# Graph aggregation pipeline: regrouping the per-tile steps of selection, attention terms and scores across PE, ScalarE and VectorE, with the loop split adjusted

A Trainium2 kernel in raw Bass, reviewed for correctness before it was run.

## The reference

~~~python
import numpy as np
import jax
import jax.numpy as jnp
def _softmax(x, axis=-1):
    return jax.nn.softmax(x, axis=axis)
def _gelu(x):
    return jax.nn.gelu(x, approximate=True)
def _silu(x):
    return jax.nn.silu(x)
def _sigmoid(x):
    return jax.nn.sigmoid(x)
def _layernorm(x, axis=-1, eps=1e-05):
    m = jnp.mean(x, axis=axis, keepdims=True)
    v = jnp.var(x, axis=axis, keepdims=True)
    return (x - m) / jnp.sqrt(v + eps)
def _scatter_add(tgt, idx, src, axis=0):
    return tgt.at[idx].add(src)
def _segment_sum(src, seg, n):
    return jax.ops.segment_sum(src, seg, n)
kernel_name = 'mk_gnn_ffn_d1_gnn_r64_79c2c3'
def setup_inputs(seed: int=0):
    np.random.seed(seed)
    _w = jnp.asarray
    def _rec_inputs():
        import jax
        import jax.numpy as jnp
        _gk = jax.random.key(seed)
        x = -8.776e-05 + 1 * jax.random.normal(jax.random.fold_in(_gk, 1), (20000, 256), jnp.float32)
        src = jax.random.randint(jax.random.fold_in(_gk, 2), (10000,), 0, 20000, jnp.int32)
        dst = jax.random.randint(jax.random.fold_in(_gk, 3), (10000,), 0, 20000, jnp.int32)
        _o = jnp.argsort(dst, stable=True)
        src = src[_o]
        dst = dst[_o]
        return (x, src, dst)
    x, src, dst = _rec_inputs()
    def _L0_gnn_setup():
        import jax, jax.numpy as jnp
        import numpy as np
        N = 20000
        E = 5000
        IN = 256
        HID = 512
        OUT = 256
        H = 4
        C1 = HID // 2 // H
        NEG_SLOPE = 0.2
        def gat_conv(x, src, dst, W, a_s, a_d, b, heads, ch):
            h = (x @ W).reshape(-1, heads, ch)
            al_s = jnp.einsum('nhc,hc->nh', h, a_s)
            al_d = jnp.einsum('nhc,hc->nh', h, a_d)
            e = jax.nn.leaky_relu(al_s[src] + al_d[dst], NEG_SLOPE)
            m = jax.ops.segment_max(e, dst, num_segments=N)
            ex = jnp.exp(e - m[dst])
            denom = jax.ops.segment_sum(ex, dst, num_segments=N)
            alpha = ex / denom[dst]
            out = jax.ops.segment_sum(alpha[:, :, None] * h[src], dst, num_segments=N)
            return out.reshape(-1, heads * ch) + b
        key = jax.random.key(seed)
        ks = jax.random.split(key, 10)
        s = 0.1
        return {'x': jax.random.normal(ks[0], (N, IN), jnp.float32), 'edge_index': jax.random.randint(ks[1], (2, E), 0, N, dtype=jnp.int64), 'W1': jax.random.normal(ks[2], (IN, H * C1), jnp.float32) * s, 'att_src1': jax.random.normal(ks[3], (H, C1), jnp.float32) * s, 'att_dst1': jax.random.normal(ks[4], (H, C1), jnp.float32) * s, 'b1': jax.random.normal(ks[5], (H * C1,), jnp.float32) * s, 'W2': jax.random.normal(ks[6], (H * C1, OUT), jnp.float32) * s, 'att_src2': jax.random.normal(ks[7], (1, OUT), jnp.float32) * s, 'att_dst2': jax.random.normal(ks[8], (1, OUT), jnp.float32) * s, 'b2': jax.random.normal(ks[9], (OUT,), jnp.float32) * s}
    _L0_gnn_all = _L0_gnn_setup()
    _L0_gnn_in = {k: v for k, v in _L0_gnn_all.items() if k in ('W1', 'att_src1', 'att_dst1', 'b1', 'W2', 'att_src2', 'att_dst2', 'b2')}
    del _L0_gnn_all
    def _L0_ffn_setup():
        import jax, jax.numpy as jnp
        import numpy as np
        BN_EPS = 0.001
        def _bn(h, g, b, m, v):
            return g * (h - m) * jax.lax.rsqrt(v + BN_EPS) + b
        key = jax.random.key(seed)
        ks = jax.random.split(key, 8)
        B, F, Df = (256, 64, 256)
        E, H, D = (8, 256, 256)
        s1 = 1.0 / np.sqrt(Df)
        s2 = 1.0 / np.sqrt(H)
        return {'x': jax.random.normal(ks[0], (B, F, Df), jnp.float32), 'Wr': jax.random.normal(ks[1], (Df, E), jnp.float32) * s1, 'br': jnp.zeros((E,), jnp.float32), 'W1': jax.random.normal(ks[2], (E, Df, H), jnp.float32) * s1, 'b1': jnp.zeros((E, H), jnp.float32), 'g1': jnp.ones((E, H), jnp.float32), 'be1': jnp.zeros((E, H), jnp.float32), 'm1': jnp.zeros((E, H), jnp.float32), 'v1': jnp.ones((E, H), jnp.float32), 'W2': jax.random.normal(ks[3], (E, H, H), jnp.float32) * s2, 'b2': jnp.zeros((E, H), jnp.float32), 'g2': jnp.ones((E, H), jnp.float32), 'be2': jnp.zeros((E, H), jnp.float32), 'm2': jnp.zeros((E, H), jnp.float32), 'v2': jnp.ones((E, H), jnp.float32), 'Wo': jax.random.normal(ks[4], (E, H, D), jnp.float32) * s2, 'bo': jnp.zeros((E, D), jnp.float32)}
    _L0_ffn_all = _L0_ffn_setup()
    _L0_ffn_in = {k: v for k, v in _L0_ffn_all.items() if k in ('Wr', 'br', 'W1', 'b1', 'g1', 'be1', 'm1', 'v1', 'W2', 'b2', 'g2', 'be2', 'm2', 'v2', 'Wo', 'bo')}
    del _L0_ffn_all
    return {'x': x, 'src': src, 'dst': dst, 'L0_gnn_W1': _L0_gnn_in['W1'], 'L0_gnn_att_src1': _L0_gnn_in['att_src1'], 'L0_gnn_att_dst1': _L0_gnn_in['att_dst1'], 'L0_gnn_b1': _L0_gnn_in['b1'], 'L0_gnn_W2': _L0_gnn_in['W2'], 'L0_gnn_att_src2': _L0_gnn_in['att_src2'], 'L0_gnn_att_dst2': _L0_gnn_in['att_dst2'], 'L0_gnn_b2': _L0_gnn_in['b2'], 'L0_ffn_Wr': _L0_ffn_in['Wr'], 'L0_ffn_br': _L0_ffn_in['br'], 'L0_ffn_W1': _L0_ffn_in['W1'], 'L0_ffn_b1': _L0_ffn_in['b1'], 'L0_ffn_g1': _L0_ffn_in['g1'], 'L0_ffn_be1': _L0_ffn_in['be1'], 'L0_ffn_m1': _L0_ffn_in['m1'], 'L0_ffn_v1': _L0_ffn_in['v1'], 'L0_ffn_W2': _L0_ffn_in['W2'], 'L0_ffn_b2': _L0_ffn_in['b2'], 'L0_ffn_g2': _L0_ffn_in['g2'], 'L0_ffn_be2': _L0_ffn_in['be2'], 'L0_ffn_m2': _L0_ffn_in['m2'], 'L0_ffn_v2': _L0_ffn_in['v2'], 'L0_ffn_Wo': _L0_ffn_in['Wo'], 'L0_ffn_bo': _L0_ffn_in['bo']}
def reference(x, src, dst, L0_gnn_W1, L0_gnn_att_src1, L0_gnn_att_dst1, L0_gnn_b1, L0_gnn_W2, L0_gnn_att_src2, L0_gnn_att_dst2, L0_gnn_b2, L0_ffn_Wr, L0_ffn_br, L0_ffn_W1, L0_ffn_b1, L0_ffn_g1, L0_ffn_be1, L0_ffn_m1, L0_ffn_v1, L0_ffn_W2, L0_ffn_b2, L0_ffn_g2, L0_ffn_be2, L0_ffn_m2, L0_ffn_v2, L0_ffn_Wo, L0_ffn_bo):
    import jax
    import jax.numpy as jnp
    def _L0_gnn_ref(x, edge_index, W1, att_src1, att_dst1, b1, W2, att_src2, att_dst2, b2):
        import jax, jax.numpy as jnp
        import numpy as np
        N = 20000
        E = 5000
        IN = 256
        HID = 512
        OUT = 256
        H = 4
        C1 = HID // 2 // H
        NEG_SLOPE = 0.2
        def gat_conv(x, src, dst, W, a_s, a_d, b, heads, ch):
            h = (x @ W).reshape(-1, heads, ch)
            al_s = jnp.einsum('nhc,hc->nh', h, a_s)
            al_d = jnp.einsum('nhc,hc->nh', h, a_d)
            e = jax.nn.leaky_relu(al_s[src] + al_d[dst], NEG_SLOPE)
            m = jax.ops.segment_max(e, dst, num_segments=N)
            ex = jnp.exp(e - m[dst])
            denom = jax.ops.segment_sum(ex, dst, num_segments=N)
            alpha = ex / denom[dst]
            out = jax.ops.segment_sum(alpha[:, :, None] * h[src], dst, num_segments=N)
            return out.reshape(-1, heads * ch) + b
        loop = jnp.arange(N, dtype=edge_index.dtype)
        src = jnp.concatenate([edge_index[0], loop])
        dst = jnp.concatenate([edge_index[1], loop])
        h1 = jax.nn.relu(gat_conv(x, src, dst, W1, att_src1, att_dst1, b1, H, C1))
        return gat_conv(h1, src, dst, W2, att_src2, att_dst2, b2, 1, OUT)
    def _L0_ffn_ref(x, Wr, br, W1, b1, g1, be1, m1, v1, W2, b2, g2, be2, m2, v2, Wo, bo):
        import jax, jax.numpy as jnp
        import numpy as np
        BN_EPS = 0.001
        def _bn(h, g, b, m, v):
            return g * (h - m) * jax.lax.rsqrt(v + BN_EPS) + b
        feat = jnp.mean(x, axis=0)
        w = jax.nn.softmax(feat @ Wr + br, axis=-1)
        h = jnp.einsum('bfd,edh->bfeh', x, W1) + b1
        h = jax.nn.relu(_bn(h, g1, be1, m1, v1))
        h = jnp.einsum('bfeh,ehk->bfek', h, W2) + b2
        h = jax.nn.relu(_bn(h, g2, be2, m2, v2))
        y = jnp.einsum('bfeh,ehd->bfed', h, Wo) + bo
        return jnp.einsum('bfed,fe->bfd', y, w)
    edge_index = jnp.stack([src, dst])
    x = x + _L0_gnn_ref(_layernorm(x, axis=-1), edge_index, L0_gnn_W1, L0_gnn_att_src1, L0_gnn_att_dst1, L0_gnn_b1, L0_gnn_W2, L0_gnn_att_src2, L0_gnn_att_dst2, L0_gnn_b2)
    x = x + _L0_ffn_ref(_layernorm(x, axis=-1)[None], L0_ffn_Wr, L0_ffn_br, L0_ffn_W1, L0_ffn_b1, L0_ffn_g1, L0_ffn_be1, L0_ffn_m1, L0_ffn_v1, L0_ffn_W2, L0_ffn_b2, L0_ffn_g2, L0_ffn_be2, L0_ffn_m2, L0_ffn_v2, L0_ffn_Wo, L0_ffn_bo)[0]
    return x
_drawn_inputs = setup_inputs
def setup_inputs(seed=0):
    import zlib
    import numpy as np
    out = dict(_drawn_inputs(seed))
    spreads = {'L0_ffn_br': (0.0, 0.497),
     'L0_ffn_b1': (0.0, 0.63),
     'L0_ffn_g1': (1.0, 0.6),
     'L0_ffn_be1': (0.0, 0.648),
     'L0_ffn_m1': (0.0, 0.644),
     'L0_ffn_v1': (1.0, 0.6),
     'L0_ffn_b2': (0.0, 0.446),
     'L0_ffn_g2': (1.0, 0.589),
     'L0_ffn_be2': (0.0, 0.471),
     'L0_ffn_m2': (0.0, 0.454),
     'L0_ffn_v2': (1.0, 0.6),
     'L0_ffn_bo': (0.0, 0.328)}
    factors = {}
    for name, (base, spread) in spreads.items():
        noise = np.random.default_rng([zlib.crc32(name.encode()), seed]).standard_normal(out[name].shape)
        drawn = base * np.exp(spread * noise) if base else spread * noise
        out[name] = jnp.asarray(drawn.astype(out[name].dtype))
    for name, factor in factors.items():
        out[name] = (out[name] * factor).astype(out[name].dtype)
    return out
~~~

## The kernel before

This version passed the check below.

Parts that the change does not touch are left out, as marked.

~~~python
import numpy as np
import concourse.bass as bass
from concourse import mybir
from contextlib import ExitStack
F32 = mybir.dt.float32
F32R = mybir.dt.float32r
BF16 = mybir.dt.bfloat16
I32 = mybir.dt.int32
ALU = mybir.AluOpType
ACT = mybir.ActivationFunctionType
AX = mybir.AxisListType
P = 128
LN_EPS = 1e-5
BN_EPS = 1e-3
SLOPE = 0.2
BIG = 3e38
NOWHERE = 1 << 20
TILE = 128
GROUP = 8
SUPER = 4
def ring(eng, count, front, back, slots=2):
    front(0, 0, 0)
    for i in range(slots):
        front(i + 1, (i + 1) % slots, (i + 1) // slots)
        back(i, i, 0)
    turns = (count - 1) // slots
    if turns > 1:
        with eng.Fori(1, turns) as k:
            for q in range(slots):
                front(slots * k + q + 1, (q + 1) % slots, k + (q + 1) // slots)
                back(slots * k + q, q, k)
    for i in range(slots * turns, count):
        if i + 1 < count:
            front(i + 1, (i + 1) % slots, (i + 1) // slots)
# ... lines 35 to 61 left out
def gnn_ffn(nc, x, src, dst, W1, as1, ad1, b1, W2, as2, ad2, b2, Wr, br,
            fW1, fb1, g1, be1, m1, v1, fW2, fb2, g2, be2, m2, v2, Wo, bo, out):
    N, D = x.shape
    E = src.shape[0]
    HEADS, CH = as1.shape
    HID = HEADS * CH
    NE, _, FH = fW1.shape
    KD = D // P
    KH = FH // P
    SROWS = P * SUPER
    NSUPER = -(-N // SROWS)
    TAIL = N - (NSUPER - 1) * SROWS
    NT = NSUPER * SROWS // TILE
    NG = NT // GROUP
    NPAD = NT * TILE
    EROWS = 125
    ECOLS = E // EROWS
# ... lines 79 to 82 left out
    def dram(name, shape, dt=F32):
        return nc.dram_tensor(name, shape, dt, kind="Internal").ap()
# ... lines 85 to 90 left out
    def sem(name, ctx=top):
        return ctx.enter_context(nc.semaphore(name))
    def sb(ctx, name, shape, dt=F32):
        return ctx.enter_context(nc.sbuf_tensor(name, shape, dt))
    def ps(ctx, name, shape, dt=F32):
        return ctx.enter_context(nc.psum_tensor(name, shape, dt))
# ... lines 97 to 127 left out
def phase_edges_and_layer1(v):
    nc, sem, sb, ps = v["nc"], v["sem"], v["sb"], v["ps"]
    N, D, E, HEADS, CH, HID, NE, FH = (v[n] for n in ("N", "D", "E", "HEADS", "CH", "HID", "NE", "FH"))
    KD, KH, NSUPER, TAIL, NT, EROWS, ECOLS, NPAD = (v[n] for n in ("KD", "KH", "NSUPER", "TAIL", "NT", "EROWS", "ECOLS", "NPAD"))
# ... lines 132 to 137 left out
    HCOLS = W1COLS
    with ExitStack() as ctx:
        S = lambda name: sem("a_" + name, ctx)
# ... lines 141 to 159 left out
        KHID = HID // P
# ... lines 161 to 403 left out
def phase_edge_by_edge(v, layer):
    nc, sem, sb = v["nc"], v["sem"], v["sb"]
    E, NT = v["E"], v["NT"]
    H = v["HEADS"] if layer == 1 else 1
    F = v["HID"] if layer == 1 else v["D"]
    COLS = v["W1COLS"] if layer == 1 else v["W2COLS"]
    C = F // H
# ... lines 411 to 413 left out
    with ExitStack() as ctx:
        S = lambda name: sem(f"s{layer}_" + name, ctx)
        T = lambda name, shape, dt=F32: sb(ctx, f"s{layer}_" + name, shape, dt)
# ... lines 417 to 451 left out
                    sp.dma_start(st[:], state[bass.ds(d, 1), 0:2 * H].rearrange("p (s h) -> p s h", s=2)).then_inc(rows_loaded, 16)
                    sp.wait_ge(row_ready, e + 1)
                    sp.dma_start(table[bass.ds(d, 1), :], row[:]).then_inc(rows_stored, 16)
                    sp.dma_start(state[bass.ds(d, 1), 0:2 * H].rearrange("p (s h) -> p s h", s=2), st[:]).then_inc(rows_stored, 16)
                    sp.wait_ge(rows_stored, 32 * e + 32)
                    sp.sem_inc(passed, 1)
        @block.scalar
        def _(act):
            with act.If(act.value_load(bad_i[0:1, 0:1], min_val=0, max_val=1) > 0):
                with act.Fori(0, E) as e:
                    act.wait_ge(df_ready, e + 1)
                    nc.scalar.activation(ex[:], df[:], ACT.Exp).then_inc(ex_ready, 1)
        @block.vector
        def _(dve):
            with dve.If(dve.value_load(bad_i[0:1, 0:1], min_val=0, max_val=1) > 0):
                init = Chain(dve, dve_chain, 1)
                with dve.Fori(0, NT) as t:
                    init.round(t)
                    dve.wait_ge(parts_loaded, 16 * t + 16)
                    init.link(nc.vector.tensor_tensor(first[:, 0], parts[:, 0], parts[:, 1], ALU.add))
                    nc.vector.scalar_tensor_tensor(out=first[:, 0], in0=first[:, 0], scalar=SLOPE, in1=first[:, 0],
                                                   op0=ALU.mult, op1=ALU.max)
                    nc.vector.memset(first[:, 1], 1.0).then_inc(first_ready, 1)
                chain = Chain(dve, dve_edge, 9)
                with dve.Fori(0, E) as e:
                    chain.round(e)
                    heads = lambda t: t[:, 0:F].rearrange("p (h c) -> p h c", h=H)
                    wide = lambda t: t.unsqueeze(2).broadcast_to([1, H, C])
                    dve.wait_ge(rows_loaded, 48 * e + 48)
                    chain.link(nc.vector.tensor_tensor(score[:], src_row[:, F:F + H], row[:, F + H:F + 2 * H], ALU.add))
                    chain.link(nc.vector.scalar_tensor_tensor(out=score[:], in0=score[:], scalar=SLOPE, in1=score[:],
                                                              op0=ALU.mult, op1=ALU.max))
                    chain.link(nc.vector.tensor_tensor(top[:], st[:, 0], score[:], ALU.max))
                    nc.vector.tensor_tensor(df[:, 0], st[:, 0], top[:], ALU.subtract)
                    nc.vector.tensor_tensor(df[:, 1], score[:], top[:], ALU.subtract).then_inc(df_ready, 1)
                    dve.wait_ge(ex_ready, e + 1)
                    chain.link(nc.vector.tensor_tensor(w[:, 0], st[:, 1], ex[:, 0], ALU.mult))
                    chain.link(nc.vector.tensor_tensor(st[:, 1], w[:, 0], ex[:, 1], ALU.add))
                    chain.link(nc.vector.tensor_scalar(st[:, 0], top[:], 1.0, None, ALU.mult))
                    chain.link(nc.vector.reciprocal(inv[:], st[:, 1]))
                    nc.vector.tensor_tensor(w[:, 0], w[:, 0], inv[:], ALU.mult)
                    chain.link(nc.vector.tensor_tensor(w[:, 1], ex[:, 1], inv[:], ALU.mult))
                    nc.vector.tensor_tensor(heads(add), heads(src_row), wide(w[:, 1]), ALU.mult)
                    chain.link(nc.vector.tensor_tensor(heads(row), heads(row), wide(w[:, 0]), ALU.mult))
                    nc.vector.tensor_tensor(row[:, 0:F], row[:, 0:F], add[:], ALU.add).then_inc(row_ready, 1)
                    chain.close()
def phase_aggregate(v, layer):
    nc, sem, sb, ps = v["nc"], v["sem"], v["sb"], v["ps"]
    N, D, NG = (v[n] for n in ("N", "D", "NG"))
    H = v["HEADS"] if layer == 1 else 1
    F = v["HID"] if layer == 1 else D
    COLS = v["W1COLS"] if layer == 1 else v["W2COLS"]
    C = F // H
    table = v["h1_table"] if layer == 1 else v["h2_table"]
    ident, iota_row, windows, place = v["ident"], v["iota_row"], v["windows"], v["place"]
    KF = F // P
    R = GROUP * H
    ROWS = GROUP * TILE
    SLOTS = 3
    OC = v["W2COLS"] if layer == 1 else D
    AD, ROW, MAX, NEW, SUM = 0, 2 * R, 2 * R + 2 * P, 3 * R + 2 * P, 4 * R + 2 * P
    assert SUM + 2 * R <= 512
    with ExitStack() as ctx:
        S = lambda name: sem(f"g{layer}_" + name, ctx)
        T = lambda name, shape, dt=F32: sb(ctx, f"g{layer}_" + name, shape, dt)
        sources = [T(f"sources{b}", [P, GROUP], I32) for b in range(SLOTS)]
        gat = [T(f"gat{b}", [P, GROUP, COLS]) for b in range(SLOTS)]
        own = [T(f"own{b}", [P, GROUP, COLS]) for b in range(SLOTS)]
        sel = [T(f"sel{b}", [P, GROUP, TILE]) for b in range(SLOTS)]
        selT = T("selT", [P, GROUP, P])
        ad = T("ad", [P, GROUP, 2, H])
        sc = T("sc", [P, 2, GROUP, H])
        rep = T("rep", [P, GROUP, H])
        rows_t = T("rows_t", [R, 2, P])
        news = T("news", [R, P + 1])
        pen = T("pen", [R, P + 1])
        run = T("run", [R, P])
        back_t = T("back_t", [R, P])
        mx = T("mx", [P, GROUP, H])
        df = T("df", [P, 2, GROUP, H])
        ex = [T(f"ex{b}", [P, GROUP, 2, H]) for b in range(SLOTS)]
        w = [T(f"w{b}", [P, 2, GROUP, H]) for b in range(SLOTS)]
        res = [T(f"res{b}", [P, GROUP, OC]) for b in range(SLOTS)]
        bad_far = T("bad_far", [P, 1])
        if layer == 2:
            part = [T(f"part{q}", [P, F]) for q in range(2)]
        else:
            agg = [T(f"agg{q}", [P, F]) for q in range(2)]
            aggT = [T(f"aggT{q}", [P, KF, P]) for q in range(2)]
        selp = ps(ctx, f"g{layer}_selp", [P, GROUP, P])
        small = ps(ctx, f"g{layer}_small", [P, 512])
        SUMS = 2 if layer == 1 else GROUP
        if layer == 1:
            sump = [ps(ctx, f"g1_sump{q}", [P, 512]) for q in range(SUMS)]
            aggp = [ps(ctx, f"g1_aggp{q}", [P, 512]) for q in range(2)]
            outp = ps(ctx, "g1_outp", [P, 512])
            sum_of = lambda u: sump[u % SUMS][:, 0:F]
        else:
            sump = ps(ctx, "g2_sump", [P, SUMS, F])
            sum_of = lambda u: sump[:, u, :]
        gathered = [S(f"gathered{b}") for b in range(SLOTS)]
        own_loaded = [S(f"own_loaded{b}") for b in range(SLOTS)]
        res_stored = [S(f"res_stored{b}") for b in range(SLOTS)]
        place_ready, sel_ready, selp_ready, selT_ready, ad_ready = (
            S(n) for n in ("place_ready", "sel_ready", "selp_ready", "selT_ready", "ad_ready"))
        sc_ready, rows_ready, runs_ready, max_ready, df_ready, exp_ready, msg_ready = (
            S(n) for n in ("sc_ready", "rows_ready", "runs_ready", "max_ready", "df_ready", "exp_ready", "msg_ready"))
        wsum_ready, w_ready = S("wsum_ready"), S("w_ready")
        sums_ready, agg_ready, dve_chain, tile_chain = (S(n) for n in ("sums_ready", "agg_ready", "dve_chain", "tile_chain"))
        if layer == 1:
            aggp_ready, aggT_ready, outp_ready, out_taken = (S(n) for n in ("aggp_ready", "aggT_ready", "outp_ready", "out_taken"))
        else:
            xb_ready = S("xb_ready")
        pool_chain, bad_ready = S("pool_chain"), S("bad_ready")
        block = ctx.enter_context(nc.Block())
        def tile_rows(table, g, rows=ROWS):
            return table[bass.ds(g * ROWS, rows), :].rearrange("(j p) d -> p j d", p=P)
        def groups(eng, select, weigh, tile, after=0):
            def body(g, b, k):
                for u in range(GROUP + after):
                    tile(g, b, k, u)
                    if u < GROUP and not (isinstance(g, int) and g + 1 >= NG):
                        weigh(g + 1, (b + 1) % SLOTS, k + (b + 1) // SLOTS, u)
                    if u < GROUP and not (isinstance(g, int) and g + 2 >= NG):
                        select(g + 2, (b + 2) % SLOTS, u)
            for u in range(GROUP):
                select(0, 0, u)
            for u in range(GROUP):
                weigh(0, 0, 0, u)
                select(1, 1, u)
            turns = (NG - 2) // SLOTS
            for g in range(SLOTS):
                body(g, g, 0)
            if turns > 1:
                with eng.Fori(1, turns) as k:
                    for b in range(SLOTS):
                        body(SLOTS * k + b, b, k)
            for g in range(SLOTS * turns, NG):
                body(g, g % SLOTS, g // SLOTS)
        @block.sync
        def _(sp):
            def load(g, b, k):
                wait_count(sp, agg_ready, (g - 2) * GROUP)
                sp.dma_start(own[b][:], tile_rows(table, g)).then_inc(own_loaded[b], 16)
                if layer == 2:
                    if not (isinstance(g, int) and g < SLOTS):
                        sp.wait_ge(res_stored[b], 16 * k)
                    if isinstance(g, int) and g == NG - 1:
                        full = (N - g * ROWS) // P
                        rest = N - g * ROWS - full * P
                        sp.dma_start(res[b][:, 0:full], tile_rows(v["x"], g, full * P)).then_inc(own_loaded[b], 16)
                        sp.dma_start(res[b][0:rest, full], v["x"][N - rest:N, :]).then_inc(own_loaded[b], 16)
                    else:
                        sp.dma_start(res[b][:], tile_rows(v["x"], g)).then_inc(own_loaded[b], 16)
            def store(g, b, k):
                if layer == 1:
                    sp.wait_ge(out_taken, (g + 1) * GROUP)
                    sp.dma_start(tile_rows(v["h2_table"], g), res[b][:]).then_inc(res_stored[b], 16)
                else:
                    sp.wait_ge(agg_ready, (g + 1) * GROUP)
                    sp.dma_start(tile_rows(v["x2_table"], g), res[b][:]).then_inc(res_stored[b], 16)
            ring(sp, NG, load, stores_later(store, NG, SLOTS), SLOTS)
            for b in range(SLOTS):
                sp.wait_ge(res_stored[b], 16 * ((NG - b + SLOTS - 1) // SLOTS))
        own_dmas = 1 if layer == 1 else 2
        def own_count(g, k):
            more = 1 if layer == 2 and isinstance(g, int) and g == NG - 1 else 0
            return 16 * own_dmas * k + 16 * (own_dmas + more)
        @block.gpsimd
        def _(pool):
            nc.gpsimd.memset(news[:], 1.0).then_inc(place_ready, 1)
            def gather(g, b, k):
                wait_count(pool, sums_ready, (g - 2) * GROUP)
                nc.gpsimd.tensor_copy(sources[b][:], windows[:, bass.ds(g * GROUP, GROUP), 0]).then_inc(pool_chain, 1)
                hold(pool, pool_chain, g + 1, v["waits_passed"])
                for j in range(GROUP):
                    pool.indirect_dma_start(gat[b][:, j, :], None, table,
                                            bass.IndirectOffsetOnAxis(ap=sources[b][:, j:j + 1], axis=0)).then_inc(gathered[b], 16)
            def residual(g, b, k):
                if layer == 2:
                    pool.wait_ge(own_loaded[b], own_count(g, k))
                    nc.gpsimd.tensor_tensor(res[b][:], res[b][:], v["b2_row"][:].unsqueeze(1).broadcast_to([P, GROUP, D]),
                                            ALU.add).then_inc(xb_ready, 1)
            ring(pool, NG, gather, residual, SLOTS)
        @block.scalar
        def _(act):
            def select(g, b, u):
                if u == 7:
                    act.wait_ge(selp_ready, g + 1)
                    wait_count(act, ad_ready, g)
                    for q in range(2):
                        ins = nc.scalar.activation(selT[:, q * 4:q * 4 + 4, :], selp[:, q * 4:q * 4 + 4, :], ACT.Copy)
                    ins.then_inc(selT_ready, 1)
            def weigh(g, b, k, u):
                if u == 3:
                    act.wait_ge(df_ready, g + 1)
                    nc.scalar.activation(ex[b][:].rearrange("p j s h -> p s j h"), df[:], ACT.Exp).then_inc(exp_ready, 1)
            def tile(g, b, k, u):
                if layer == 2:
                    return
                n = g * GROUP + u
                if 1 <= u <= GROUP:
                    act.wait_ge(aggp_ready, n)
                    for c in range(KF):
                        ins = nc.scalar.activation(aggT[(u - 1) % 2][:, c, :], aggp[(u - 1) % 2][:, c * P:(c + 1) * P], ACT.Relu,
                                                   bias=v["b1_col"][:, c:c + 1])
                    ins.then_inc(aggT_ready, 1)
                if u >= 2:
                    act.wait_ge(outp_ready, n - 1)
                    if u == 2 and not (isinstance(g, int) and g < SLOTS):
                        act.wait_ge(res_stored[b], 16 * k)
                    nc.scalar.activation(res[b][:, u - 2, :], outp[:, 0:OC], ACT.Copy).then_inc(out_taken, 1)
            groups(act, select, weigh, tile, 2)
        @block.vector
        def _(dve):
            nc.vector.tensor_scalar(bad_far[:], v["bad"][:], float(NOWHERE), None, ALU.mult).then_inc(bad_ready, 1)
            dve.wait_ge(bad_ready, 1)
            nc.vector.scalar_tensor_tensor(out=place[:], in0=windows[:, :, 1], scalar=bad_far[:, 0:1], in1=v["tile_base"][:],
                                           op0=ALU.add, op1=ALU.subtract).then_inc(place_ready, 1)
            dve.wait_ge(place_ready, 2)
            chain = Chain(dve, dve_chain, 10)
            chain_t = Chain(dve, tile_chain, 2 if layer == 1 else 1)
            heads = lambda t: t.rearrange("p (h c) -> p h c", h=H)
            def select(g, b, u):
                if u == 6:
                    wait_count(dve, sums_ready, (g - 2) * GROUP)
                    for j in range(GROUP):
                        ins = nc.vector.tensor_scalar(sel[b][:, j, :], iota_row[:], place[:, bass.ds(g * GROUP + j, 1)], None,
                                                      ALU.is_equal)
                    ins.then_inc(sel_ready, 1)
            def weigh(g, b, k, u):
                if u == 1:
                    chain.round(g)
                    dve.wait_ge(ad_ready, g + 1)
                    chain.link(nc.vector.tensor_copy(ad[:], small[:, AD:AD + 2 * R].rearrange("p (j s h) -> p j s h", j=GROUP, s=2)))
                    nc.vector.tensor_scalar(rep[:], place[:, bass.ds(g * GROUP, GROUP)].unsqueeze(2).broadcast_to([P, GROUP, H]),
                                            1.0, None, ALU.mult)
                    dve.wait_ge(gathered[b], 16 * GROUP * k + 16 * GROUP)
                    nc.vector.tensor_tensor(sc[:, 0], gat[b][:, :, F:F + H], ad[:, :, 1, :], ALU.add)
                    chain.link(nc.vector.tensor_tensor(sc[:, 1], ad[:, :, 0, :], ad[:, :, 1, :], ALU.add))
                    nc.vector.scalar_tensor_tensor(out=sc[:], in0=sc[:], scalar=SLOPE, in1=sc[:], op0=ALU.mult,
                                                   op1=ALU.max).then_inc(sc_ready, 1)
                if u == 2:
                    dve.wait_ge(rows_ready, g + 1)
                    chain.link(nc.vector.tensor_copy(rows_t[:], small[0:R, ROW:ROW + 2 * P].rearrange("r (s e) -> r s e", s=2)))
                    chain.link(nc.vector.tensor_tensor(news[:, 1:P], rows_t[:, 1, 1:P], rows_t[:, 1, 0:P - 1], ALU.not_equal))
                    chain.link(nc.vector.tensor_scalar(pen[:], news[:, 0:P + 1], -BIG, None, ALU.mult))
                    chain.link(nc.vector.tensor_tensor_scan(run[:], pen[:, 0:P], rows_t[:, 0, :], -BIG, ALU.add, ALU.max))
                    nc.vector.tensor_tensor_scan(back_t[:, ::-1], pen[:, 1:P + 1][:, ::-1], run[:, ::-1], -BIG, ALU.add,
                                                 ALU.max).then_inc(runs_ready, 1)
                if u == 3:
                    dve.wait_ge(max_ready, g + 1)
                    chain.link(nc.vector.tensor_tensor(mx[:], small[:, MAX:MAX + R].rearrange("p (j h) -> p j h", j=GROUP), sc[:, 1], ALU.max))
                    chain.link(nc.vector.tensor_tensor(df[:], sc[:], mx[:].unsqueeze(1).broadcast_to([P, 2, GROUP, H]), ALU.subtract))
                    nc.vector.tensor_scalar(df[:], df[:], 0.0, None, ALU.min).then_inc(df_ready, 1)
                if u == 4:
                    dve.wait_ge(exp_ready, g + 1)
                    nc.vector.scalar_tensor_tensor(
                        out=ex[b][:, :, 1, :], in0=ex[b][:, :, 1, :], scalar=-1.0,
                        in1=small[:, NEW:NEW + R].rearrange("p (j h) -> p j h", j=GROUP), op0=ALU.add, op1=ALU.mult)
                    nc.vector.tensor_tensor(
                        gat[b][:, :, 0:F].rearrange("p j (h c) -> p j h c", h=H), gat[b][:, :, 0:F].rearrange("p j (h c) -> p j h c", h=H),
                        ex[b][:, :, 0, :].unsqueeze(3).broadcast_to([P, GROUP, H, C]), ALU.mult).then_inc(msg_ready, 1)
                if u == 6:
                    sums = small[:, SUM:SUM + 2 * R].rearrange("p (j s h) -> p s j h", j=GROUP, s=2)
                    dve.wait_ge(wsum_ready, g + 1)
                    chain.link(nc.vector.tensor_scalar(w[b][:, 0], sums[:, 1], 1.0, None, ALU.add))
                    chain.link(nc.vector.tensor_tensor(w[b][:, 1], w[b][:, 0], sums[:, 0], ALU.add))
                    nc.vector.reciprocal(w[b][:, 1], w[b][:, 1]).then_inc(w_ready, 1)
                    chain.close()
            def tile(g, b, k, u):
                chain_t.round(g * GROUP + u)
                mine, q = own[b][:, u, 0:F], u % 2
                if u == 0:
                    dve.wait_ge(w_ready, g + 1)
                    if layer == 2:
                        dve.wait_ge(xb_ready, g + 1)
                if layer == 1:
                    wait_count(dve, aggp_ready, g * GROUP + u - 1)
                    chain_t.link(nc.vector.tensor_tensor(heads(agg[q][:]), heads(mine),
                                                         w[b][:, 0, u, :].unsqueeze(2).broadcast_to([P, H, C]), ALU.mult))
                dve.wait_ge(sums_ready, g * GROUP + (u if layer == 1 else u | 1) + 1)
                if layer == 1:
                    chain_t.link(nc.vector.tensor_tensor(agg[q][:], sum_of(u), agg[q][:], ALU.add))
                    nc.vector.tensor_tensor(heads(agg[q][:]), heads(agg[q][:]), w[b][:, 1, u, :].unsqueeze(2).broadcast_to([P, H, C]),
                                            ALU.mult).then_inc(agg_ready, 1)
                else:
                    chain_t.link(nc.vector.scalar_tensor_tensor(out=part[q][:], in0=mine, scalar=w[b][:, 0, u, 0:1],
                                                                in1=sum_of(u), op0=ALU.mult, op1=ALU.add))
                    nc.vector.scalar_tensor_tensor(out=res[b][:, u, :], in0=part[q][:], scalar=w[b][:, 1, u, 0:1],
                                                   in1=res[b][:, u, :], op0=ALU.mult, op1=ALU.add).then_inc(agg_ready, 1)
                chain_t.close()
            groups(dve, select, weigh, tile)
        @block.tensor
        def _(pe):
            def select(g, b, u):
                if u == 7:
                    pe.wait_ge(sel_ready, g + 1)
                    wait_count(pe, selT_ready, g)
                    for j in range(GROUP):
                        ins = nc.tensor.transpose(selp[:, j, :], sel[b][:, j, :], ident[:])
                    ins.then_inc(selp_ready, 1)
            def weigh(g, b, k, u):
                if u == 0:
                    pe.wait_ge(selT_ready, g + 1)
                    pe.wait_ge(own_loaded[b], own_count(g, k))
                    wait_count(pe, w_ready, g)
                    for j in range(GROUP):
                        ins = nc.tensor.matmul(small[:, AD + j * 2 * H:AD + (j + 1) * 2 * H], selT[:, j, :], own[b][:, j, F:F + 2 * H],
                                               start=True, stop=True)
                    ins.then_inc(ad_ready, 1)
                if u == 2:
                    pe.wait_ge(sc_ready, g + 1)
                    nc.tensor.transpose(small[0:R, ROW:ROW + P], sc[:, 0].rearrange("p j h -> p (j h)"), ident[:])
                    nc.tensor.transpose(small[0:R, ROW + P:ROW + 2 * P], rep[:].rearrange("p j h -> p (j h)"), ident[:]).then_inc(rows_ready, 1)
                if u == 3:
                    hold(pe, runs_ready, g + 1, v["waits_passed"])
                    nc.tensor.transpose(small[:, MAX:MAX + R], back_t[:], ident[0:R, 0:R])
                    nc.tensor.transpose(small[:, NEW:NEW + R], news[:, 0:P], ident[0:R, 0:R]).then_inc(max_ready, 1)
                if u == 5:
                    pe.wait_ge(msg_ready, g + 1)
                    for j in range(GROUP):
                        ins = nc.tensor.matmul(small[:, SUM + j * 2 * H:SUM + (j + 1) * 2 * H], sel[b][:, j, :],
                                               ex[b][:, j].rearrange("p s h -> p (s h)"), start=True, stop=True)
                    ins.then_inc(wsum_ready, 1)
            def tile(g, b, k, u):
                n = g * GROUP + u
                for t in ((u,) if layer == 1 else range(GROUP) if u == 0 else ()):
                    if t < GROUP:
                        wait_count(pe, agg_ready, g * GROUP + t - 1 if layer == 1 else (g - 1) * GROUP + (t | 1) + 1)
                        nc.tensor.matmul(sum_of(t), sel[b][:, t, :], gat[b][:, t, 0:F], start=True, stop=True).then_inc(sums_ready, 1)
                if layer == 2:
                    return
                if 1 <= u <= GROUP:
                    q = (u - 1) % 2
                    pe.wait_ge(agg_ready, n)
                    wait_count(pe, aggT_ready, n - 2)
                    for c in range(KF):
                        ins = nc.tensor.transpose(aggp[q][:, c * P:(c + 1) * P], agg[q][:, c * P:(c + 1) * P], ident[:])
                    ins.then_inc(aggp_ready, 1)
                if u >= 2:
                    q = u % 2
                    pe.wait_ge(aggT_ready, n - 1)
                    wait_count(pe, out_taken, n - 2)
                    for c in range(KF):
                        ins = nc.tensor.matmul(outp[:, 0:OC], aggT[q][:, c, :], v["W2x"][:, c, :],
                                               start=(c == 0), stop=(c == KF - 1))
                    ins.then_inc(outp_ready, 1)
            groups(pe, select, weigh, tile, 0 if layer == 2 else 2)
def phase_experts(v):
    nc, sem, sb, ps = v["nc"], v["sem"], v["sb"], v["ps"]
    D, NE, FH, KD, KH, NSUPER, TAIL = (v[n] for n in ("D", "NE", "FH", "KD", "KH", "NSUPER", "TAIL"))
    ident, wh, wl, scale, shift = v["ident"], v["wh"], v["wl"], v["scale"], v["shift"]
    last = NSUPER - 1
    with ExitStack() as ctx:
        S = lambda name: sem("e_" + name, ctx)
        T = lambda name, shape, dt=F32: sb(ctx, "e_" + name, shape, dt)
        xin = [T(f"xin{b}", [P, SUPER, D]) for b in range(2)]
        z = T("z", [P, SUPER, D])
        z_hi = [T(f"z_hi{b}", [P, KD, SUPER * P], F32R) for b in range(2)]
        z_lo = [T(f"z_lo{b}", [P, KD, SUPER * P], F32R) for b in range(2)]
        stats = T("stats", [P, SUPER, 6])
        mv = T("mv", [P, SUPER, 2])
        vare = T("vare", [P, SUPER])
        rstd = T("rstd", [P, SUPER])
        logit = T("logit", [P, SUPER, NE])
        top1 = T("top1", [P, SUPER])
        tot = T("tot", [P, SUPER])
        share = [T(f"share{b}", [P, SUPER, NE]) for b in range(2)]
        shareT = T("shareT", [NE, SUPER * P])
        acc = [T(f"acc{b}", [P, SUPER, D]) for b in range(2)]
        h = [T(f"h{l}", [P, KH, SUPER * P]) for l in (1, 2)]
        h_hi = [T(f"h{l}_hi", [P, KH, SUPER * P], F32R) for l in (1, 2)]
        h_lo = [T(f"h{l}_lo", [P, KH, SUPER * P], F32R) for l in (1, 2)]
        up = [ps(ctx, f"e_u{l}", [P, KH, 512]) for l in (1, 2)]
        yp = ps(ctx, "e_y", [P, SUPER, D])
        misc = ps(ctx, "e_misc", [P, 2, 512])
        x_loaded = [S(f"x_loaded{b}") for b in range(2)]
        out_stored = [S(f"out_stored{b}") for b in range(2)]
        (var_ready, rstd_ready, z_ready, zT_ready, z_hi_ready, z_lo_ready, logit_ready, exp_in, exp_ready, share_ready,
         shareT_p, shareT_ready, bias_ready, acc_ready, dve_chain) = (
            S(n) for n in ("var_ready", "rstd_ready", "z_ready", "zT_ready", "z_hi_ready", "z_lo_ready", "logit_ready", "exp_in",
                           "exp_ready", "share_ready", "shareT_p", "shareT_ready", "bias_ready", "acc_ready", "dve_chain"))
        u_ready = [S(f"u{l}_ready") for l in (1, 2)]
        hi_ready = [S(f"h{l}_hi_ready") for l in (1, 2)]
        lo_ready = [S(f"h{l}_lo_ready") for l in (1, 2)]
        y_ready, y_taken, tot_ready = S("y_ready"), S("y_taken"), S("tot_ready")
        width = lambda i: 1 if isinstance(i, int) and i == last else SUPER
        HALVES = 2
        halves = lambda i: 1 if isinstance(i, int) and i == last else HALVES
        def half_count(i, e, q):
            if isinstance(i, int) and i == last:
                return last * NE * HALVES + e + 1
            return (i * NE + e) * HALVES + q + 1
        def experts(eng, ahead, step):
            def body(i, b, k):
                for e in range(NE):
                    step(i, b, k, e)
                    if not (isinstance(i, int) and i == last):
                        ahead(i + 1, 1 - b, k + b, e)
            for e in range(NE):
                ahead(0, 0, 0, e)
            step(0, 0, 0, -1)
            body(0, 0, 0)
            body(1, 1, 0)
            turns = (NSUPER - 1) // 2
            with eng.Fori(1, turns) as k:
                body(2 * k, 0, k)
                body(2 * k + 1, 1, k)
            for i in range(2 * turns, NSUPER):
                body(i, i % 2, i // 2)
        block = ctx.enter_context(nc.Block())
        @block.sync
        def _(sp):
            def load(i, b, k):
                wait_count(sp, acc_ready, i - 1)
                if isinstance(i, int) and i == last:
                    sp.dma_start(xin[b][:, 0:1, :], row_view(v["x2_table"], i, P, 1)).then_inc(x_loaded[b], 16)
                else:
                    sp.dma_start(xin[b][:], row_view(v["x2_table"], i)).then_inc(x_loaded[b], 16)
            def store(i, b, k):
                sp.wait_ge(y_taken, half_count(i, NE - 1, halves(i) - 1))
                if isinstance(i, int) and i == last:
                    sp.dma_start(row_view(v["out"], i, TAIL, 1), acc[b][0:TAIL, 0:1, :]).then_inc(out_stored[b], 16)
                else:
                    sp.dma_start(row_view(v["out"], i), acc[b][:]).then_inc(out_stored[b], 16)
            ring(sp, NSUPER, load, stores_later(store, NSUPER))
            for b in range(2):
                sp.wait_ge(out_stored[b], 16 * (NSUPER // 2))
        @block.gpsimd
        def _(pool):
            def power(i, b, k):
                pool.wait_ge(var_ready, i + 1)
                nc.gpsimd.tensor_tensor(rstd[:], vare[:], v["eps_half"][:, 0:SUPER], ALU.pow).then_inc(rstd_ready, 1)
            ring(pool, NSUPER, power, lambda i, b, k: None)
        @block.scalar
        def _(act):
            def ahead(i, b, k, n):
                w = width(i) * P
                if n == 3:
# ... lines 892 to 1056 left out
_INS = ["x", "src", "dst", "L0_gnn_W1", "L0_gnn_att_src1", "L0_gnn_att_dst1", "L0_gnn_b1", "L0_gnn_W2", "L0_gnn_att_src2",
# ... lines 1058 to 1060 left out
def kernel(**inputs):
# ... lines 1062 to 1067 left out
    for name in _INS:
        a = _np.ascontiguousarray(inputs[name])
        arrays[f"in_{name}"] = a
        args.append(nc.dram_tensor(f"in_{name}", a.shape, _mybir.dt.from_np(a.dtype), kind="ExternalInput").ap())
    shape = inputs["x"].shape
    args.append(nc.dram_tensor("out_0", shape, _mybir.dt.float32, kind="ExternalOutput").ap())
# ... lines 1074 to 1077 left out
~~~

## The change

The change shortens the serial hand-off chain in the aggregation phase. The matmul that spreads own-row attention terms over edges moves from the start of `weigh` for group g+1 to the end of `select` for group g+2, so its result is ready before VectorE begins the group's scores. Selection, its transposes, the scores and the row transposes each move one tile step earlier. `select` now also receives the round number `k`, and fewer groups run inside the dynamic loop so that the last group's larger load count is always known at build time.

~~~diff
--- before.py
+++ after.py
@@ -572,15 +572,15 @@
                     tile(g, b, k, u)
                     if u < GROUP and not (isinstance(g, int) and g + 1 >= NG):
                         weigh(g + 1, (b + 1) % SLOTS, k + (b + 1) // SLOTS, u)
                     if u < GROUP and not (isinstance(g, int) and g + 2 >= NG):
-                        select(g + 2, (b + 2) % SLOTS, u)
+                        select(g + 2, (b + 2) % SLOTS, k + (b + 2) // SLOTS, u)
             for u in range(GROUP):
-                select(0, 0, u)
+                select(0, 0, 0, u)
             for u in range(GROUP):
                 weigh(0, 0, 0, u)
-                select(1, 1, u)
-            turns = (NG - 2) // SLOTS
+                select(1, 1, 0, u)
+            turns = (NG - 3) // SLOTS
             for g in range(SLOTS):
                 body(g, g, 0)
             if turns > 1:
                 with eng.Fori(1, turns) as k:
@@ -634,10 +634,10 @@
                                             ALU.add).then_inc(xb_ready, 1)
             ring(pool, NG, gather, residual, SLOTS)
         @block.scalar
         def _(act):
-            def select(g, b, u):
-                if u == 7:
+            def select(g, b, k, u):
+                if u == 6:
                     act.wait_ge(selp_ready, g + 1)
                     wait_count(act, ad_ready, g)
                     for q in range(2):
                         ins = nc.scalar.activation(selT[:, q * 4:q * 4 + 4, :], selp[:, q * 4:q * 4 + 4, :], ACT.Copy)
@@ -671,17 +671,17 @@
             dve.wait_ge(place_ready, 2)
             chain = Chain(dve, dve_chain, 10)
             chain_t = Chain(dve, tile_chain, 2 if layer == 1 else 1)
             heads = lambda t: t.rearrange("p (h c) -> p h c", h=H)
-            def select(g, b, u):
-                if u == 6:
+            def select(g, b, k, u):
+                if u == 5:
                     wait_count(dve, sums_ready, (g - 2) * GROUP)
                     for j in range(GROUP):
                         ins = nc.vector.tensor_scalar(sel[b][:, j, :], iota_row[:], place[:, bass.ds(g * GROUP + j, 1)], None,
                                                       ALU.is_equal)
                     ins.then_inc(sel_ready, 1)
             def weigh(g, b, k, u):
-                if u == 1:
+                if u == 0:
                     chain.round(g)
                     dve.wait_ge(ad_ready, g + 1)
                     chain.link(nc.vector.tensor_copy(ad[:], small[:, AD:AD + 2 * R].rearrange("p (j s h) -> p j s h", j=GROUP, s=2)))
                     nc.vector.tensor_scalar(rep[:], place[:, bass.ds(g * GROUP, GROUP)].unsqueeze(2).broadcast_to([P, GROUP, H]),
@@ -743,29 +743,29 @@
                 chain_t.close()
             groups(dve, select, weigh, tile)
         @block.tensor
         def _(pe):
-            def select(g, b, u):
-                if u == 7:
+            def select(g, b, k, u):
+                if u == 6:
                     pe.wait_ge(sel_ready, g + 1)
                     wait_count(pe, selT_ready, g)
                     for j in range(GROUP):
                         ins = nc.tensor.transpose(selp[:, j, :], sel[b][:, j, :], ident[:])
                     ins.then_inc(selp_ready, 1)
-            def weigh(g, b, k, u):
-                if u == 0:
+                if u == 7:
                     pe.wait_ge(selT_ready, g + 1)
                     pe.wait_ge(own_loaded[b], own_count(g, k))
                     wait_count(pe, w_ready, g)
                     for j in range(GROUP):
                         ins = nc.tensor.matmul(small[:, AD + j * 2 * H:AD + (j + 1) * 2 * H], selT[:, j, :], own[b][:, j, F:F + 2 * H],
                                                start=True, stop=True)
                     ins.then_inc(ad_ready, 1)
-                if u == 2:
+            def weigh(g, b, k, u):
+                if u == 1:
                     pe.wait_ge(sc_ready, g + 1)
                     nc.tensor.transpose(small[0:R, ROW:ROW + P], sc[:, 0].rearrange("p j h -> p (j h)"), ident[:])
                     nc.tensor.transpose(small[0:R, ROW + P:ROW + 2 * P], rep[:].rearrange("p j h -> p (j h)"), ident[:]).then_inc(rows_ready, 1)
-                if u == 3:
+                if u == 2:
                     hold(pe, runs_ready, g + 1, v["waits_passed"])
                     nc.tensor.transpose(small[:, MAX:MAX + R], back_t[:], ident[0:R, 0:R])
                     nc.tensor.transpose(small[:, NEW:NEW + R], news[:, 0:P], ident[0:R, 0:R]).then_inc(max_ready, 1)
                 if u == 5:
~~~

## The check

The check is the build for the chip, then a run in the instruction-level simulator with its race detector on. The run must end, and the outputs must be finite and agree with the reference within bounds. The ways it can end:

A. it passes
B. a data race: two accesses to the same memory (SBUF, PSUM or DRAM) that nothing orders, a PSUM bank conflict among them
C. a semaphore race: a wait that different increments can meet, or an increment or clear that is not ordered with a wait and can change what the wait sees
D. deadlock or hang: instructions wait on each other for ever, whether the build finds the cycle, the simulator stops, or the run times out
E. NaN or inf turns up in an output or on the way
F. wrong values: finite, but they differ from the reference by more than the check allows
G. a read of memory that was never written or still holds another tile's data, or an access out of bounds
H. the build refuses the kernel: no space, an operand or instruction that the hardware rules do not allow, or a check of the builder such as low-precision accumulation
I. the chip stops the program with an error

## The review, before the run

Sizes: N = 20000 gives NSUPER = 40, NT = 160, NG = 20, SLOTS = 3.

**Loop split.** `turns = (NG - 3) // SLOTS` is 5. Static bodies cover g = 0–2, the `Fori` covers 3–14, and the tail covers 15–19, so each group runs once. The dynamic loop's furthest `select` is group 16. `select(19, …)` comes from static body 17 with b = 1 and k = 6. In layer 2 `own_count(19, 6)` is 192 + 48 = 240, which matches six loads of 32 plus the final three-DMA load. With the old `turns` = 6, group 19 would have been symbolic and its extra 16 missed. The new bound is needed and sufficient.

**Signatures.** All three `select` definitions take `k`, and all three call sites pass it.

**PSUM bank `small`.** AD, ROW, MAX, NEW and SUM share one bank, so every PE write must follow the previous VectorE read.
- AD of g+2, in body g at u = 7, waits `w_ready` ≥ g+2. That count follows VectorE's SUM reads for g+1.
- ROW waits `sc_ready`, after the linked copy out of AD.
- MAX and NEW wait `runs_ready`. SUM waits `msg_ready`, after the read of NEW.

The cyclic write order AD, ROW, MAX/NEW, SUM is unchanged, so the start flags act as before.

**`selp` and `selT`.** PE rewrites `selp` for group g after `selT_ready` ≥ g. ScalarE rewrites `selT` after `ad_ready` ≥ g, when the previous AD matmul has read it. The AD matmul waits `selT_ready` ≥ g+1. All safe.

**`sel[b]`.** The write for g+2 reuses the slot of g−1 and waits `sums_ready` ≥ 8g. This covers the sums of g−1, and PE order covers that group's earlier transposes and weight sums.

**`own[b]`.** `load(g)` waits `agg_ready` ≥ 8(g−2), so group g−3 has finished. Its AD matmul precedes that through `ad_ready`.

**VectorE scratch.** Moving the scores to u = 0 rewrites `ad`, `rep` and `sc` after the previous group's `rows_ready` was already waited on. The chain still has 2 + 4 + 2 + 2 = 10 links, and `chain.round(g)` still comes first.

**Deadlock, body g, layer 1.**
- VectorE u = 0 needs AD of g+1, issued in PE body g−1 at u = 7.
- PE u = 1 needs `sc_ready` from VectorE u = 0.
- PE u = 2 waits `runs_ready`. VectorE reaches it after tile 2, whose sum PE issues before that hold.
- ScalarE u = 6 waits `selp_ready` ≥ g+3. PE u = 6 first needs `aggT_ready` ≥ 8g+5 and `out_taken` ≥ 8g+4, both supplied by ScalarE u = 5, plus `sel_ready` from VectorE u = 5.
- PE u = 7 needs `selT_ready` from ScalarE u = 6 and `w_ready` from VectorE u = 6. VectorE tile 6 needs only PE tile 6.

In layer 2 all eight sums are issued at u = 0, so these cycles are looser. The prologue closes too: `select(0)` issues AD before `weigh(0)`, and `select(1)` at u = 7 needs `w_ready` ≥ 1, met by VectorE u = 6.

**Least trusted place: SyncE's order.** PE now needs `load(g+2)` inside body g, before its u = 8 and 9. SyncE runs front(g+1), back(g), front(g+2). If back(g) stored g, layer 1 would wait `out_taken` ≥ 8(g+1), which needs PE u = 9: a deadlock. `stores_later` is not shown. Its name and its `SLOTS` argument point to a delay. A delay of two would already have hung the passing version, since layer 2's `load(3)` waits for `store(0)`. With a delay of one, back(g) stores g−1 and needs `out_taken` ≥ 8g, complete from body g−1. `load(g+2)` then needs `agg_ready` ≥ 8g, also complete.

**Other.** Arithmetic, shapes, dtypes, PSUM allocation and SBUF sizes are unchanged.

Chances: A 88%, B 3%, C 1%, D 5%, E 0.5%, F 1%, G 0.5%, H 0.7%, I 0.3%.

Forecast: A

## The result

The version passed the check.

## An earlier try

An earlier version of this change failed with a semaphore race:

~~~text
SemaphoreRace: PE (I-7817) waits for semaphore $201 g2_own_loaded1 >= 224, which can be met by SP (I-6131) (incremented it to 208), SP (I-6133) (incremented it to 224) and also by SP (I-6133) (incremented it to 224), SP (I-6134) (incremented it to 240): on hardware the wait may pass after either.
~~~

From that version to this one:

~~~diff
--- before.py
+++ after.py
@@ -573,19 +573,19 @@
                     if u < GROUP and not (isinstance(g, int) and g + 1 >= NG):
                         weigh(g + 1, (b + 1) % SLOTS, k + (b + 1) // SLOTS, u)
                     if u < GROUP and not (isinstance(g, int) and g + 2 >= NG):
                         select(g + 2, (b + 2) % SLOTS, k + (b + 2) // SLOTS, u)
             for u in range(GROUP):
                 select(0, 0, 0, u)
             for u in range(GROUP):
                 weigh(0, 0, 0, u)
                 select(1, 1, 0, u)
-            turns = (NG - 2) // SLOTS
+            turns = (NG - 3) // SLOTS
             for g in range(SLOTS):
                 body(g, g, 0)
             if turns > 1:
                 with eng.Fori(1, turns) as k:
                     for b in range(SLOTS):
                         body(SLOTS * k + b, b, k)
             for g in range(SLOTS * turns, NG):
                 body(g, g % SLOTS, g // SLOTS)
         @block.sync
~~~

## Why

**The earlier try decides the loop bound.** That version had the same moved steps but kept `turns = (NG - 2) // SLOTS`. With N = 20000, NG is 20, so `turns` was 6 and the `Fori` covered groups 3 to 17. The last symbolic body, group 17, called `select(g + 2, …)` for group 19 with a symbolic `g`.

`own_count` adds its extra 16 only when `isinstance(g, int) and g == NG - 1`. For the symbolic call with k = 6 in layer 2 it gave 192 + 32 = 224. Slot 1 holds groups 1, 4, 7, 10, 13 and 16, which bring `own_loaded[1]` to 192. SyncE's `ring` issues `load(19)` with a build-time index, as three DMAs that raise it to 208, 224 and 240.

A wait for 224 therefore asks for two DMAs' worth out of three in flight. The tool reported exactly that on `g2_own_loaded1 >= 224`. The Trainium skill's page "DMA: Bandwidth & Descriptors" says why it matters: a DMA's increment arrives in parts from several engines, so an intermediate value does not say which bytes have landed. The `own` rows that the AD matmul reads could still be missing.

With `turns = (NG - 3) // SLOTS`, `turns` is 5 and the loop covers 3 to 14. Its furthest `select` is for group 16. Group 19 comes from the static body 17, and the wait is 240, which only all three DMAs can reach. In general the furthest symbolic `select` is `SLOTS * turns + 1`, which must stay at or below NG − 2. The old bound was enough while PE called `own_count` from `weigh`, one group ahead. In layer 1 `own_dmas` is 1 and no extra is added, so this count was never at risk there.

**The shared PSUM bank `small`.** The AD matmul now runs at u = 7 of the previous body. `wait_count(pe, w_ready, g)` keeps it behind VectorE's last read of the SUM columns of the group before. The scores' `dve.wait_ge(ad_ready, g + 1)` orders the read of AD. Without the `w_ready` wait, the PE write could meet VectorE's SUM read in one bank (not run).

**The place of the AD matmul.** In layer 1, PE in body g issues tile 6, then the AD matmul at u = 7. VectorE runs tile 6 and then, in `weigh` at u = 6, releases `w_ready`. Tile 6 waits for the sum that PE issued earlier, so PE's later wait is met. Had the AD matmul stood at u = 5, PE would wait on `w_ready` ahead of its tile 6. VectorE would wait in its tile 6 for that sum before reaching `w_ready`. Neither could move (not run).

**Reused buffers.** `sel[b]` for group g+2 overwrites the slot of g−1 after `wait_count(dve, sums_ready, (g - 2) * GROUP)`, where the argument is g+2, so the count is 8g. `selp` waits on `selT_ready`, and `selT` waits on `ad_ready`. VectorE rewrites `sc` and `rep` after it has passed the previous group's `rows_ready`, which PE raises after reading them.

**Not settled.** The bodies of `wait_count`, `hold`, `Chain` and `stores_later` are left out, so their part rests on the passing run. The runs show one problem size, and no run shows whether the regrouping made the kernel faster.

## On a chip

The page "PSUM — Partial Sum Buffer" of the Trainium skill says that two engines in one bank and quadrant at once raise an error and corrupt data, so the chip relies on the same semaphore order around `small` that the simulator checked. Whether the earlier steps shorten the run on a chip rests on nothing shown.

## The review in hindsight

The forecast was right, and the step that decided it was the loop split: "With the old `turns` = 6, group 19 would have been symbolic and its extra 16 missed." The earlier try shows exactly this, as a wait for 224 on a semaphore that goes through 208, 224 and 240. The review worked out 240 for the new version from `own_count(19, 6)` and matched it against the DMAs that `load` issues, which is the check that tells the two versions apart.

The doubt over SyncE's order was also handled soundly. The review derived from `load(3)` waiting on `store(0)` that a store delay of two would have hung the version that already passed, and then closed the case of a delay of one with counts. What remained rested on a helper that is left out, and the review said so.

## What to carry to other kernels

When a step moves further ahead in a software pipeline, recompute how many trips the dynamic loop may take, because a last-group case that a helper picks at build time is missed when the index is symbolic. Follow every helper that tests `isinstance(g, int)` to the furthest group the loop body passes to it, and compare its wait value with the full list of increments on that semaphore. A DMA wait that stops short of the total while several DMAs are in flight does not say which data has landed.
